# A change to a kernel

A Trainium2 kernel in raw Bass. Each change is traced through the code before it is run; then its result is given, and at the end why.

## The inputs

From the reference program:

~~~python
kernel_name = 'mk_perceiver_d4_seqx_r8_5e0c7f'
~~~

The reference program's inputs, by name, type and shape:

~~~text
x: float32 [128, 32, 128]
ctx_2048: float32 [128, 257, 256]
mask_BxS2_if0: int32 [128, 257]
L0_xattn_W_in: float32 [128, 128]
L0_xattn_b_in: float32 [128]
L0_xattn_g_res: float32 [128]
L0_xattn_g_init: float32 [256]
L0_attn_Wq: float32 [128, 128]
L0_attn_Wk: float32 [128, 32]
L0_attn_Wv: float32 [128, 32]
L0_attn_Wo: float32 [128, 128]
L0_ffn_w_q: float32 [128, 2048]
L0_ffn_bn_gamma: float32 [2048]
L0_ffn_bn_beta: float32 [2048]
L0_ffn_keys: float32 [8, 32, 2, 128]
L0_ffn_down_embed: float32 [1024, 128]
L0_ffn_up_embed: float32 [1024, 128]
L1_xattn_w_qkv: float32 [384, 128]
L1_xattn_w_proj: float32 [128, 128]
L1_xattn_b_proj: float32 [128]
L1_attn_W_in: float32 [128, 512]
L1_attn_conv_w: float32 [256, 1, 4]
L1_attn_W_x: float32 [256, 32]
L1_attn_W_dt: float32 [16, 256]
L1_attn_b_dt: float32 [256]
L1_attn_W_Bp: float32 [16, 256]
L1_attn_D_param: float32 [256]
L1_attn_W_out: float32 [256, 128]
L1_ffn_W_fc: float32 [512, 128]
L1_ffn_ln_w: float32 [512]
L1_ffn_ln_b: float32 [512]
L1_ffn_W_proj: float32 [128, 512]
L2_xattn_Wq: float32 [128, 1024]
L2_xattn_Wkv: float32 [256, 2048]
L2_xattn_null_kv: float32 [2, 64]
L2_xattn_Wout: float32 [1024, 128]
L2_xattn_ln_scale: float32 [128]
L2_xattn_ln_bias: float32 [128]
L2_attn_Wq: float32 [128, 128]
L2_attn_bq: float32 [128]
L2_attn_Wk: float32 [128, 128]
L2_attn_bk: float32 [128]
L2_attn_Wv: float32 [128, 128]
L2_attn_bv: float32 [128]
L2_attn_temperature: float32 [16, 1, 1]
L2_ffn_w1: float32 [512, 128]
L2_ffn_b1: float32 [512]
L2_ffn_w2: float32 [128, 512]
L2_ffn_b2: float32 [128]
L3_xattn_W_in: float32 [128, 128]
L3_xattn_b_in: float32 [128]
L3_xattn_g_res: float32 [128]
L3_xattn_g_init: float32 [256]
L3_attn_Wf: float32 [128, 1, 1]
L3_attn_Wi: float32 [128, 1, 1]
L3_attn_Wh: float32 [128, 1, 1]
L3_ffn_W_lin: float32 [128, 128]
L3_ffn_b_lin: float32 [128]
L3_ffn_gate_w: float32 [8, 128]
L3_ffn_left: float32 [8, 128, 4]
L3_ffn_right: float32 [8, 4, 128]
~~~

## The kernel

This version passes the check below. Parts that the changes do not touch are left out, as marked.

~~~python
from contextlib import ExitStack
import concourse.bass as bass
import numpy as np
from concourse import mybir
F32 = mybir.dt.float32
BF16 = mybir.dt.bfloat16
I32 = mybir.dt.int32
U32 = mybir.dt.uint32
ALU = mybir.AluOpType
ACT = mybir.ActivationFunctionType
X = mybir.AxisListType.X
XY = mybir.AxisListType.XY
ds = bass.ds
B, SEQ, D = 128, 32, 128
CTX, CD = 257, 256
P = 128
BT = P // SEQ
TILES = B * SEQ // P
HEADS = 16
G = 4
# ... lines 21 to 41 left out
    scale = 1.0 / np.sqrt(hd)
# ... lines 43 to 46 left out
    lag = np.where((k >= j) & (k // SEQ == j // SEQ), k - j, 0)
# ... lines 48 to 52 left out
        self.nc, self.dram, self.sems = nc, dram, []
# ... lines 54 to 60 left out
        self.psum = ctx.enter_context(nc.psum_tensor("psum", [P, 8, 512], F32))
    def c(self, name):
        return self.const[:, CONST_AT[name]:CONST_AT[name] + CONST_WIDTHS[name]]
    def sem(self, name):
        handle = self.nc.alloc_semaphore(name=name)
        self.sems.append(handle)
        return handle
# ... lines 68 to 72 left out
    def __init__(self, core, stage, name, S, bank, transposed=True, rms=False, pack=1):
        nc = core.nc
        self.core, self.nc, self.S, self.bank, self.rms, self.pack = core, nc, S, bank, rms, pack
        sb = lambda n, w: stage.enter_context(nc.sbuf_tensor(f"{name}_front_{n}_sb", [P, S, w], F32))
# ... lines 77 to 79 left out
            self.xnT = sb("xnT", P)
        self.moments, self.rstd_done, self.normed, self.turned, self.xnT_done = (
            core.sem(f"{name}_front_{n}") for n in ("moments", "rstd_done", "normed", "turned", "xnT_done"))
    def streams(self, only):
        return range(self.S) if only is None else range(only, only + 1)
    def dve_moments(self, dve, n, only=None):
        dve.drain()
        for s in self.streams(only):
            self.nc.vector.bn_stats(self.stats[:, s, :], self.core.x[:, ds(n + s, 1), :])
        dve.drain()
        for s in self.streams(only):
            self.nc.vector.bn_aggr(self.mv[:, s, :], self.stats[:, s, :]).then_inc(self.moments, 1)
    def pool_rstd(self, pool, n, only=None):
        streams = self.streams(only)
        lo, hi, count = streams[0], streams[-1] + 1, len(streams)
        var = self.mv[:, lo:hi, 1:2]
        column = lambda k: self.var[:, lo:hi, k:k + 1]
        spread_s = lambda t: t[:, :].rearrange("p (s a) -> p s a", a=1).to_broadcast([P, count, 1])
        eps, half = spread_s(self.core.eps), spread_s(self.core.half)
        pool.wait_ge(self.moments, n + hi)
        self.nc.gpsimd.tensor_tensor(column(0), var, eps, ALU.add)
        if self.rms:
            pool.drain()
            self.nc.gpsimd.tensor_tensor(column(1), column(0), eps, ALU.mult)
            pool.drain()
            self.nc.gpsimd.tensor_tensor(column(0), column(1), var, ALU.add)
        pool.drain()
        self.nc.gpsimd.tensor_tensor(self.rstd[:, lo:hi, :], column(0), half, ALU.pow).then_inc(self.rstd_done, count)
    def dve_normalise(self, dve, n, only=None):
        for s in self.streams(only):
            dve.wait_ge(self.rstd_done, n + s + 1)
            self.nc.vector.tensor_scalar(self.xn[:, s, :], self.core.x[:, ds(n + s, 1), :], self.mv[:, s, 0:1],
                                         self.rstd[:, s, :], ALU.subtract, ALU.mult).then_inc(self.normed, 1)
    def pe_transpose(self, pe, n, only=None):
        for s in self.streams(only):
            pe.wait_ge(self.normed, n + s + 1)
            self.nc.tensor.transpose(self.bank(s)[:, 0:P], self.xn[:, s, :],
                                     self.core.c("ident")).then_inc(self.turned, 1)
    def act_copy(self, act, n, only=None):
# ... lines 119 to 123 left out
def load(eng, items, sem):
    for dst, src in items:
        eng.dma_start(dst, src).then_inc(sem, 16)
    return 16 * len(items)
def add_to_x(core, t, update):
    return core.nc.vector.tensor_tensor(core.x[:, ds(t, 1), :], core.x[:, ds(t, 1), :], update, ALU.add)
def over_steps(eng, steps, step):
    with eng.Fori(0, steps - 1) as it:
        step(it, True)
    step(steps - 1, False)
# ... lines 134 to 143 left out
    nc, dram = core.nc, core.dram
    LOADS = 4
    with ExitStack() as st:
        sb = lambda n, shape, dt=F32: st.enter_context(nc.sbuf_tensor(f"start_{n}", shape, dt))
# ... lines 148 to 161 left out
        halves = sb("halves", [P, TILES])
# ... lines 163 to 259 left out
def depool_cross(core, name):
    nc, dram = core.nc, core.dram
    S, PACK = 8, 4
    with ExitStack() as st:
        sb = lambda n, shape, dt=F32: st.enter_context(nc.sbuf_tensor(f"{name}_{n}", shape, dt))
# ... lines 265 to 271 left out
        front = Front(core, st, name, S, lambda s: core.psum[:, s // PACK, s % PACK * P:s % PACK * P + P], rms=True,
                      pack=PACK)
        out = lambda u: core.psum[:, 2 + u, :].rearrange("p (s d) -> p s d", d=D)
        w_in, w_done, copied, patch_done, x_b_done, out_done, added = (core.sem(f"{name}_{n}") for n in (
            "w_in", "w_done", "copied", "patch_done", "x_b_done", "out_done", "added"))
        block = st.enter_context(nc.Block())
        U = S // PACK
# ... lines 279 to 288 left out
            def step(it, more):
                for u in range(U):
                    pool.wait_ge(out_done, it * U + u + 1)
                    nc.gpsimd.tensor_tensor(patch[:, 4 * u:4 * u + 4, :], core.ctx_n[:, ds(it * S + 4 * u, PACK), :], g4,
                                            ALU.mult).then_inc(patch_done, 1)
                for u in range(U):
                    pool.wait_ge(added, it * U + u + 1)
                    nc.gpsimd.tensor_tensor(x_b[:, 4 * u:4 * u + 4, :], core.x[:, ds(it * S + 4 * u, PACK), :], b4,
                                            ALU.add).then_inc(x_b_done, 1)
                if more:
                    front.pool_rstd(pool, (it + 1) * S)
# ... lines 300 to 312 left out
            def step(it, more):
                if more:
                    front.dve_moments(dve, (it + 1) * S)
                    dve.wait_ge(front.turned, (it + 1) * S)
                    front.dve_normalise(dve, (it + 1) * S)
                for u in range(U):
                    dve.wait_ge(out_done, (it + 1) * U + u + 1)
                    x = core.x[:, ds(it * S + 4 * u, PACK), :]
                    dve.wait_ge(x_b_done, it * U + u + 1)
                    nc.vector.tensor_tensor(x, x_b[:, 4 * u:4 * u + 4, :], out(u), ALU.add).then_inc(added, 1)
# ... lines 323 to 347 left out
    nc, dram = core.nc, core.dram
    W = 4
    with ExitStack() as st:
        sb = lambda n, shape, dt=F32: st.enter_context(nc.sbuf_tensor(f"{name}_{n}", shape, dt))
# ... lines 352 to 366 left out
        front = Front(core, st, name, W, bank_a)
# ... lines 368 to 389 left out
            def step(t, j, live):
                if live(3):
                    normalise(t - 3, (j - 3) % W)
                if live(-1):
                    front.pool_rstd(pool, t + 1 - (j + 1) % W, only=(j + 1) % W)
                if live(1):
                    mask(t - 1, (j - 1) % W)
# ... lines 397 to 400 left out
            def turn_copy(t, s):
                act.wait_ge(turned, t + 1)
                nc.scalar.copy(probT[:, s, :, :], bank_a(s).rearrange("p (b w) -> p b w", b=BT)).then_inc(probT_done, 1)
# ... lines 404 to 413 left out
            def step(t, j, live):
                if live(0):
                    front.act_copy(act, t - j, only=j)
                if live(3):
                    turn_copy(t - 3, (j - 3) % W)
                if live(0):
                    v_copy(t, j)
                if live(3):
                    mix_copy(t - 3, (j - 3) % W)
                if live(2):
                    exp(t - 2, (j - 2) % W)
# ... lines 425 to 475 left out
            def project(t, s):
                pe.wait_ge(front.xnT_done, t + 1)
                for f in range(4):
                    nc.tensor.matmul(bank_b(s)[:, f * P:(f + 1) * P], w_qk[:, f, :], front.xnT[:, s, :], start=True, stop=True)
                for b in range(BT):
                    for g in range(G):
                        last = nc.tensor.matmul(bank_a(s)[32 * g:32 * g + 32, b * 32:(b + 1) * 32],
                                                front.xnT[:, s, b * 32:(b + 1) * 32], w_v[:, g, :], start=True, stop=True)
                last.then_inc(projected, 1)
# ... lines 485 to 490 left out
            def turn(t, s):
                pe.wait_ge(normal, t + 1)
                for b in range(BT):
                    last = nc.tensor.transpose(bank_a(s)[:, b * P:(b + 1) * P],
                                               prob[:, s, b * G:(b + 1) * G, :].rearrange("p g k -> p (g k)"), core.c("ident"))
                last.then_inc(turned, 1)
# ... lines 497 to 508 left out
            def step(t, j, live):
                if live(0):
                    if live(4):
                        pe.wait_ge(added, t - 3)
                    front.pe_transpose(pe, t - j, only=j)
                if live(3):
                    turn(t - 3, (j - 3) % W)
                if live(0):
                    project(t, j)
                if live(3):
                    mix(t - 3, (j - 3) % W)
                    out(t - 3, (j - 3) % W)
                if live(1):
                    score(t - 1, (j - 1) % W)
            pe.wait_ge(w_in, 16 * (2 + G))
            pipelined(pe, W, -1, 4, step)
def product_key_experts(core, name):
    nc, dram = core.nc, core.dram
    H, K, TOP, KG = 8, 32, 8, 16
    E = K * K
    with ExitStack() as outer:
        keep = lambda n, shape, dt=F32: outer.enter_context(nc.sbuf_tensor(f"{name}_{n}", shape, dt))
# ... lines 531 to 536 left out
        S, RING = 2, 4
        sb = keep
# ... lines 539 to 545 left out
        bias = sb("bias", [P, S, H])
# ... lines 547 to 558 left out
        front = Front(core, outer, f"{name}2", S, lambda s: core.psum[:, 7, 0:P])
# ... lines 560 to 635 left out
        def _(dve):
# ... lines 637 to 641 left out
            def tops(s, groups):
                for g in groups:
                    ins = nc.vector.max(top[:, s, g, :], sims[:, s, g, :])
# ... lines 645 to 760 left out
def query_keys(core, name, w_sim, b_sim, down, up, experts_in):
    nc, dram = core.nc, core.dram
    S, KG, K = 4, 16, 32
    TOKENS = B * SEQ
    with ExitStack() as st:
        sb = lambda n, shape, dt=F32: st.enter_context(nc.sbuf_tensor(f"{name}_keys_{n}", shape, dt))
# ... lines 767 to 780 left out
        halves = sb("halves", [P, KG])
        front = Front(core, st, f"{name}1", S, None, transposed=False)
# ... lines 783 to 803 left out
        def _(dve):
# ... lines 805 to 818 left out
            for k in range(4):
                ins = nc.vector.tensor_tensor(spread_w[:, k * 512:(k + 1) * 512], w_q[:, k * 512:(k + 1) * 512],
# ... lines 821 to 871 left out
def context_attention(core, name):
    nc, dram = core.nc, core.dram
    KEYS = CTX + SEQ
    scale = 8 ** -0.5
    with ExitStack() as outer:
        keep = lambda n, shape, dt=F32: outer.enter_context(nc.sbuf_tensor(f"{name}_{n}", shape, dt))
# ... lines 878 to 883 left out
        w_in, v_sent = core.sem(f"{name}_w_in"), core.sem(f"{name}_v_sent")
# ... lines 885 to 987 left out
        def _(act):
            def exps(t, b):
                for g in range(G):
                    act.wait_ge(maxed, (t * BT + b) * G + g + 1)
                    ins = nc.scalar.activation(prob[:, b % 2, g, :], scores(g), ACT.Exp, bias=nmax[:, b % 2, g:g + 1],
                                               accum_out=total[:, b % 2, g:g + 1])
                ins.then_inc(exped, 1)
            def tile(t, before, last):
                for b in range(BT):
# ... lines 997 to 1001 left out
                    nc.scalar.copy(endT[:, b % 2, :, :], turned_end).then_inc(end_copied, 1)
            act.wait_ge(zeroed, 1)
# ... lines 1004 to 1043 left out
        def _(pe):
            def score(t, b):
                pe.wait_ge(k_in[b], (t + 1) * 16)
                pe.wait_ge(prepared, t * BT + b + 1)
                for g in range(G):
                    rows = slice(32 * g, 32 * g + 32)
                    ins = nc.tensor.matmul(scores(g), q_bd[rows, b % 2, :, :].rearrange("p j w -> p (j w)"),
                                           k_all[rows, b, :], start=True, stop=True)
                ins.then_inc(scored, 1)
            def turn(t, b):
                n = t * BT + b
                turns = lambda k: [nc.tensor.transpose(turned_bank(k)[:, g, :], prob[:, b % 2, g, k * P:(k + 1) * P],
                                                       core.c("ident")) for g in range(G)][-1]
                pe.wait_ge(copied1, n + 1)
                turns(1).then_inc(turned1, 1)
                pe.wait_ge(copied0, n + 1)
                turns(0).then_inc(turned0, 1)
                pe.wait_ge(end_copied, n + 1)
                pe.wait_ge(ended, n + 1)
                for s in range(2):
                    ins = nc.tensor.transpose(turned_end[:, s, :],
                                              end[:, b % 2, 2 * s:2 * s + 2, :].rearrange("p g k -> p (g k)"), core.c("ident"))
                ins.then_inc(turned_tail, 1)
            def project(t):
                nc.tensor.matmul(OUT, attnT[:, :], w_proj[:, :], start=True, stop=False)
                nc.tensor.matmul(OUT, core.ones[0:1, :], b_proj[:, :], start=False, stop=True).then_inc(out_done, 1)
            def mix_values(t, b, before):
# ... lines 1071 to 1086 left out
                for g in range(G):
                    ins = nc.tensor.matmul(mix(g), v_end[:, g % 2, b, g // 2, :], endT[:, b % 2, g // 2, :],
                                           start=False, stop=True)
                ins.then_inc(mixed, 1)
# ... lines 1091 to 1100 left out
            pe.sem_inc(scored, BT)
            pe.sem_inc(spread_out, 2)
            pe.sem_inc(mixed, 2)
            for done in (copied0, copied1, end_copied):
                pe.sem_inc(done, 1)
# ... lines 1106 to 1111 left out
def own_qkv(core, name, qT, kT, v, v_rows, v_sent, scale, w_in, w_proj, b_proj):
    nc, dram = core.nc, core.dram
    S, U = 8, 2
    with ExitStack() as st:
        w = st.enter_context(nc.sbuf_tensor(f"{name}_w", [D, 3 * D], F32))
        front = Front(core, st, name, S, lambda s: core.psum[:, s // 4, s % 4 * P:s % 4 * P + P], pack=4)
        made, q_done, kv_done = (core.sem(f"{name}_own_{n}") for n in ("made", "q_done", "kv_done"))
# ... lines 1119 to 1133 left out
        def _(act):
            with act.Fori(0, TILES // S) as it:
                front.act_copy(act, it * S)
                for u in range(U):
                    act.wait_ge(made, it * U + u + 1)
                    nc.scalar.activation(qT[:, ds(it * S + 4 * u, 4), :], tiles(core.psum[:, 2 + u, :]), ACT.Copy,
                                         scale=scale).then_inc(q_done, 1)
# ... lines 1141 to 1149 left out
        @block.tensor
        def _(pe):
            pe.wait_ge(w_in, 48)
            pe.sem_inc(q_done, U)
            with pe.Fori(0, TILES // S) as it:
                front.pe_transpose(pe, it * S)
                for u in range(U):
                    xnT = front.xnT[:, 4 * u:4 * u + 4, :].rearrange("p s w -> p (s w)")
                    pe.wait_ge(front.xnT_done, it * S + 4 * u + 4)
                    pe.wait_ge(q_done, it * U + u + 1)
                    nc.tensor.matmul(core.psum[:, 2 + u, :], w[:, 0:D], xnT, start=True, stop=True)
                    nc.tensor.matmul(core.psum[:, 4 + u, :], w[:, D:2 * D], xnT, start=True, stop=True)
                    for s in range(4):
                        last = nc.tensor.matmul(core.psum[:, 6 + u, s * P:(s + 1) * P], front.xnT[:, 4 * u + s, :],
                                                w[:, 2 * D:3 * D], start=True, stop=True)
# ... lines 1165 to 1343 stand in the diff
    C = H // P
    with ExitStack() as st:
        sb = lambda n, shape, dt=F32: st.enter_context(nc.sbuf_tensor(f"{name}_{n}", shape, dt))
        w_fc = sb("w_fc", [D, H])
        w_proj = sb("w_proj", [P, C, D])
        ln_w = sb("ln_w", [P, C])
        ln_b = sb("ln_b", [P, C])
        row = sb("row", [1, D])
        mass = sb("mass", [P, 2])
        limit = sb("limit", [P, 2, 2])
        low = sb("low", [P, H])
        h = sb("h", [P, S, H])
        hT = sb("hT", [P, S, C, P])
        h_stats, h_mv = sb("h_stats", [P, S, 6]), sb("h_mv", [P, S, 2])
        h_var, h_rstd = sb("h_var", [P, S, 1]), sb("h_rstd", [P, S, 1])
        bank_a = lambda s: core.psum[:, 2 * s, :]
        bank_b = lambda s: core.psum[:, 2 * s + 1, :]
        front = Front(core, st, name, S, bank_a)
        (w_in, masses, summed, w_done, row_made, row_done, wide, gelued, h_moments, h_rstd_done, h_normed, turned,
         hT_done, out_done, added) = (core.sem(f"{name}_{n}") for n in (
# ... lines 1364 to 1371 left out
        def _(pool):
            def step(it, more):
                n = it * S
                for s in range(S):
                    pool.wait_ge(h_moments, n + s + 1)
                    nc.gpsimd.tensor_tensor(h_var[:, s, :], h_mv[:, s, 1:2], core.eps[:, :], ALU.add)
                pool.drain()
                for s in range(S):
                    nc.gpsimd.tensor_tensor(h_rstd[:, s, :], h_var[:, s, :], core.half[:, :],
                                            ALU.pow).then_inc(h_rstd_done, 1)
                if more:
                    front.pool_rstd(pool, n + S)
# ... lines 1384 to 1386 left out
        def _(act):
            act.wait_ge(row_made, 1)
            nc.scalar.copy(row[:, :], core.psum[0:1, 6, 0:D]).then_inc(row_done, 1)
            with act.Fori(0, TILES // S) as it:
# ... lines 1391 to 1395 left out
                for s in range(S):
                    act.wait_ge(turned, n + s + 1)
                    nc.scalar.copy(hT[:, s, :, :], bank_a(s).rearrange("p (c w) -> p c w", c=C)).then_inc(hT_done, 1)
        @block.vector
        def _(dve):
# ... lines 1401 to 1420 left out
            def step(it, more):
                n = it * S
                for s in range(S):
                    dve.wait_ge(gelued, n + s + 1)
                    nc.vector.bn_stats(h_stats[:, s, :], h[:, s, :])
                dve.drain()
                for s in range(S):
                    nc.vector.bn_aggr(h_mv[:, s, :], h_stats[:, s, :]).then_inc(h_moments, 1)
                for s in range(S):
                    dve.wait_ge(h_rstd_done, n + s + 1)
                    nc.vector.tensor_scalar(h[:, s, :], h[:, s, :], h_mv[:, s, 0:1], h_rstd[:, s, :], ALU.subtract,
                                            ALU.mult).then_inc(h_normed, 1)
                if more:
                    front.dve_moments(dve, n + S)
                    front.dve_normalise(dve, n + S)
                for s in range(S):
                    dve.wait_ge(out_done, n + s + 1)
                    add_to_x(core, n + s, bank_b(s)[:, 0:D]).then_inc(added, 1)
# ... lines 1439 to 1442 left out
        def _(pe):
# ... lines 1444 to 1451 left out
            pe.sem_inc(added, S)
            pe.wait_ge(row_done, 1)
            with pe.Fori(0, TILES // S) as it:
                n = it * S
                front.pe_transpose(pe, n)
                for s in range(S):
                    pe.wait_ge(added, n + s + 1)
                    pe.wait_ge(front.xnT_done, n + s + 1)
                    nc.tensor.matmul(bank_b(s), front.xnT[:, s, :], w_fc[:, :], start=True, stop=True).then_inc(wide, 1)
                for s in range(S):
# ... lines 1462 to 1465 left out
                    last.then_inc(turned, 1)
# ... lines 1467 to 1472 left out
def wide_context_attention(core, name):
    with ExitStack() as outer:
        keep = lambda n, shape, dt=F32: outer.enter_context(core.nc.sbuf_tensor(f"{name}_{n}", shape, dt))
# ... lines 1476 to 1479 left out
        xnT = keep("xnT", [D, TILES, P])
# ... lines 1481 to 1485 left out
def fold_weights(core, name, m_h, u_h, w_null, v_null, last_rows):
    nc, dram = core.nc, core.dram
    F = 64
    with ExitStack() as st:
        sb = lambda n, shape, dt=F32: st.enter_context(nc.sbuf_tensor(f"{name}_{n}", shape, dt))
# ... lines 1491 to 1494 left out
        rows = sb("rows", [B, HEADS, D])
        rows_made, rows_done, rows_out = (core.sem(f"{name}_{n}") for n in ("rows_made", "rows_done", "rows_out"))
        qk_in, vo_in, diag_done, m_made, m_out, u_made, u_out, null_made = (core.sem(f"{name}_{n}") for n in (
# ... lines 1498 to 1569 left out
def transposed_tokens(core, name, xnT, w_null, null_tok):
    nc = core.nc
    S, U = 8, 2
    with ExitStack() as st:
        front = Front(core, st, name, S, lambda s: core.psum[:, s // 4, s % 4 * P:s % 4 * P + P], transposed=False, pack=4)
# ... lines 1575 to 1606 left out
def wide_attention(core, name, st, m_h, u_h, v_null, last_rows, xnT, null_tok):
    nc, dram = core.nc, core.dram
# ... lines 1609 to 1612 left out
    sb = lambda n, shape, dt=F32: st.enter_context(nc.sbuf_tensor(f"{name}_{n}", shape, dt))
# ... lines 1614 to 1636 left out
     lastT_done, mixed, mix_out, tail_in, out_done, z_copied, z_done, z_used) = (core.sem(f"{name}_{n}") for n in (
         "ln_in", "zeroed", "q_made", "q_out", "null_first", "null_rest", "scored", "maxed", "exped",
         "scaled", "turned", "probT_done", "lastT_done", "mixed", "mix_out", "tail_in", "out_done", "z_copied",
         "z_done", "z_used"))
# ... lines 1641 to 1722 left out
    def _(act):
        def exps(t, u):
            s = u % 2
            act.wait_ge(maxed, t * UNITS + u + 1)
            for g in range(2):
                ins = nc.scalar.activation(prob[:, s, g, :], scores(s)[:, g, :], ACT.Exp,
                                           bias=nmax[:, s, g:g + 1], accum_out=total[:, s, g:g + 1])
# ... lines 1730 to 1879 left out
def folded_attention(core, name):
    nc, dram = core.nc, core.dram
    S = 4
    CH = S * BT
    with ExitStack() as st:
        sb = lambda n, shape, dt=F32: st.enter_context(nc.sbuf_tensor(f"{name}_{n}", shape, dt))
# ... lines 1886 to 1889 left out
        bias = sb("bias", [P, 3 * D])
# ... lines 1891 to 1893 left out
        rows = sb("rows", [P, 2, 3, CH, SEQ])
# ... lines 1895 to 1905 left out
        front = Front(core, st, name, S, bank_a)
# ... lines 1907 to 1935 left out
                def step(it, more):
                    if more:
                        front.dve_moments(dve, (it + 1) * S)
                        dve.wait_ge(front.turned, (it + 1) * S)
                        front.dve_normalise(dve, (it + 1) * S)
                    for s in range(S):
                        dve.wait_ge(projected, it * S + s + 1)
                        nc.vector.tensor_tensor(qkv[:, ds(it * S + s, 1), :, :].rearrange("p t f d -> p (t f d)"),
                                                bank_b(s)[:, 0:3 * D], bias[:, :], ALU.add).then_inc(qkv_done, 1)
# ... lines 1945 to 2069 left out
def quantised_ffn(core, name):
    nc, dram = core.nc, core.dram
    S, H = 4, 512
    C = H // P
    ROUND = 1.5 * 2.0 ** 23
    with ExitStack() as st:
        sb = lambda n, shape, dt=F32: st.enter_context(nc.sbuf_tensor(f"{name}_{n}", shape, dt))
# ... lines 2077 to 2093 left out
        scale = sb("scale", [P, 2])
# ... lines 2095 to 2098 left out
        front = Front(core, st, name, S, bank_a, transposed=False)
# ... lines 2100 to 2120 left out
        def _(act):
            with act.Fori(0, TILES // S) as it:
# ... lines 2123 to 2126 left out
                for s in range(S):
                    act.wait_ge(wide, n + s + 1)
                    nc.scalar.activation(h[:, ds(n + s, 1), :], bank_b(s), ACT.Gelu,
                                         scale=scale[:, 0:1]).then_inc(gelued, 1)
# ... lines 2131 to 2256 left out
def min_gru(core, name):
    nc, dram = core.nc, core.dram
    S, U = 8, 2
    N = S // U * P
    with ExitStack() as st:
        sb = lambda n, shape, dt=F32: st.enter_context(nc.sbuf_tensor(f"{name}_{n}", shape, dt))
        w = sb("w", [D, 3])
        neg = sb("neg", [D, 3])
        soft = sb("soft", [P, U, 2, N])
# ... lines 2266 to 2272 left out
        bank = lambda s: core.psum[:, s // 4, s % 4 * P:s % 4 * P + P]
        front = Front(core, st, name, S, bank, pack=4)
        unit = lambda u: front.xnT[:, u * 4:u * 4 + 4, :].rearrange("p s w -> p (s w)")
        (w_in, signed, softs, diffs, gates, states, out_done) = (core.sem(f"{name}_{n}") for n in (
            "w_in", "signed", "softs", "diffs", "gates", "states", "out_done"))
# ... lines 2278 to 2307 left out
        def _(dve):
            dve.wait_ge(w_in, 16)
            nc.vector.tensor_scalar(neg[:, :], w[:, :], -1.0, None, ALU.mult)
            def step(it, more):
# ... lines 2312 to 2356 left out
def lora_experts(core, name):
    nc, dram = core.nc, core.dram
    S, E, R = 4, 8, 4
    with ExitStack() as st:
        sb = lambda n, shape, dt=F32: st.enter_context(nc.sbuf_tensor(f"{name}_{n}", shape, dt))
# ... lines 2362 to 2365 left out
        gate = sb("gate", [P, S, E])
# ... lines 2367 to 2375 left out
        front = Front(core, st, name, S, bank_a)
        (w_in, gated, shifted, exped, weighted, turned, narrowT_done, out_done) = (core.sem(f"{name}_{n}") for n in (
# ... lines 2378 to 2388 left out
        def _(act):
            with act.Fori(0, TILES // S) as it:
# ... lines 2391 to 2396 left out
                for s in range(S):
                    act.wait_ge(turned, n + s + 1)
                    nc.scalar.copy(narrowT[:, s, :], bank_a(s)[0:E * R, 0:P]).then_inc(narrowT_done, 1)
        @block.vector
        def _(dve):
            def step(it, more):
# ... lines 2403 to 2448 left out
        def _(pe):
            pe.wait_ge(w_in, 64)
            with pe.Fori(0, TILES // S) as it:
                n = it * S
                front.pe_transpose(pe, n)
                for s in range(S):
                    pe.wait_ge(front.xnT_done, n + s + 1)
                    nc.tensor.matmul(bank_a(s)[:, P:P + E + E * R], front.xnT[:, s, :], w_gate[:, :], start=True,
                                     stop=True).then_inc(gated, 1)
                for s in range(S):
                    pe.wait_ge(weighted, n + s + 1)
                    nc.tensor.transpose(bank_a(s)[0:E * R, 0:P],
                                        narrow[:, s, :, :].rearrange("p e r -> p (e r)"),
                                        core.c("ident")).then_inc(turned, 1)
# ... lines 2463 to 2468 left out
def finish(core):
    nc = core.nc
    stored = core.sem("stored")
# ... lines 2472 to 2478 left out
        core = Core(nc, dram, ctx)
# ... lines 2480 to 2499 left out
def layouts(v):
# ... lines 2501 to 2513 left out
    a["L0_ffn_w_q"] = v["L0_ffn_w_q"]
    a["L0_ffn_w_q_T"] = v["L0_ffn_w_q"].T.reshape(16, P, D).transpose(1, 0, 2)
    a["L0_ffn_keys"] = v["L0_ffn_keys"].transpose(3, 2, 0, 1).reshape(P, 16, 32)
    a["L0_ffn_gamma"] = v["L0_ffn_bn_gamma"].reshape(16, P).T
    a["L0_ffn_beta"] = v["L0_ffn_bn_beta"].reshape(16, P).T
    a["L0_ffn_down_T"] = v["L0_ffn_down_embed"].T
    a["L0_ffn_up"] = v["L0_ffn_up_embed"].reshape(8, P, D).transpose(1, 0, 2)
    a["ctx_T"] = v["ctx_2048"].transpose(0, 2, 1)
    qk_rows, v_by_half = np.split(v["L1_xattn_w_qkv"], [2 * D])
    a["L1_xattn_w_qkv_T"] = np.concatenate([qk_rows, v_by_half.reshape(2, 2, 32, D).transpose(1, 0, 2, 3).reshape(D, D)]).T
    a["L1_xattn_w_proj_T"] = v["L1_xattn_w_proj"].T
    a["L1_xattn_b_proj"] = v["L1_xattn_b_proj"].reshape(1, D)
    halves = lambda t: t.reshape(2, P, -1).transpose(1, 0, 2)
    a["L1_attn_W_in"] = v["L1_attn_W_in"].reshape(D, 4, P)
    a["L1_attn_W_x"] = halves(v["L1_attn_W_x"])
# ... lines 2529 to 2535 stand in the diff
    a["L1_ffn_W_proj_T"] = v["L1_ffn_W_proj"].T.reshape(4, P, D).transpose(1, 0, 2)
    a["L1_ffn_ln_w"] = v["L1_ffn_ln_w"].reshape(4, P).T
    a["L1_ffn_ln_b"] = v["L1_ffn_ln_b"].reshape(4, P).T
    F = 64
    heads = lambda w: w.reshape(-1, HEADS, F).transpose(2, 1, 0)
    a["L2_xattn_WqT"] = heads(v["L2_xattn_Wq"])
    a["L2_xattn_WkT"] = heads(v["L2_xattn_Wkv"][:, 0:HEADS * F])
    a["L2_xattn_WvT"] = heads(v["L2_xattn_Wkv"][:, HEADS * F:])
    a["L2_xattn_Wo"] = v["L2_xattn_Wout"].reshape(HEADS, F, D).transpose(1, 0, 2)
    a["L2_xattn_null_kv_T"] = v["L2_xattn_null_kv"].T
    a["L2_xattn_ln_scale"] = v["L2_xattn_ln_scale"].reshape(1, D)
    a["L2_xattn_ln_bias"] = v["L2_xattn_ln_bias"].reshape(1, D)
    a["L2_xattn_ctx_last_T"] = v["ctx_2048"][:, CTX - 1, :].T.reshape(2, P, B).transpose(1, 0, 2)
    a["L2_attn_Wqkv"] = np.concatenate([v[f"L2_attn_W{f}"] for f in "qkv"], axis=1)
# ... lines 2550 to 2567 left out
    dram = {k: nc.dram_tensor(f"{k}_dram", a.shape, mybir.dt.from_np(a.dtype), kind="ExternalInput").ap()
            for k, a in arrays.items()}
# ... lines 2570 to 2573 left out
~~~

## The check

Each version is built for the chip and then run in the instruction-level simulator with its race detector on. The run must end, and the outputs must be finite and agree with the reference within bounds. A version can fail by a data race, a semaphore race, a deadlock, NaN or inf, wrong values, a read of memory that it has not written, or a refusal by the build. The simulator fills memory that was never written with NaN and refuses most reads of bytes that still belong to an earlier tile.

## Change 1, to the kernel above

~~~diff
--- before.py
+++ after.py
@@ -1165,179 +1165,210 @@
                     last.then_inc(made, 1)
 def gated_scan(core, name):
     nc, dram = core.nc, core.dram
-    V, W, C, N = 2, 4, 2, 512
-    S = V * W
-    R = 16
+    W, C, N, R = 4, 2, 512, 16
+    STEPS = TILES // W
+    TAPS = 4
+    TOP = 1.0
     with ExitStack() as st:
         sb = lambda n, shape, dt=F32: st.enter_context(nc.sbuf_tensor(f"{name}_{n}", shape, dt))
         w_in = sb("w_in", [D, 2 * C, P])
-        w_x = sb("w_x", [P, C, 2 * R])
-        w_dt = sb("w_dt", [2 * R, C, P])
-        w_bp = sb("w_bp", [2 * R, C, P])
+        taps = sb("taps", [D, TAPS, C, P])
+        w_u = sb("w_u", [D, TAPS, C, P])
+        w_x = sb("w_x", [P, C, G, 2 * R])
+        w_low = sb("w_low", [P, P])
         w_out = sb("w_out", [P, C, D])
-        taps = sb("taps", [P, C, 4])
         b_dt = sb("b_dt", [P, C])
+        below = sb("below", [P, C])
         skip = sb("skip", [P, C])
-        conv = sb("conv", [P, V, C, N])
-        u = sb("u", [P, V, C, N])
-        z = sb("z", [P, V, C, N])
-        low = sb("low", [2 * R, V, N])
-        soft = sb("soft", [P, V, C, N])
-        dt = sb("dt", [P, V, C, N])
-        ub = sb("ub", [P, V, C, N])
-        y = sb("y", [P, V, C, N])
-        bank = lambda v, k: core.psum[:, 4 * v + k, :]
-        in_bank = (1, 2, 3, 0)
-        b_bank = (3, 0)
-        front = Front(core, st, name, S, lambda s: bank(s // W, 0)[:, s % W * P:(s % W + 1) * P], transposed=False)
-        xnT = sb("xnT", [D, V, N])
-        (wts_in, zeroed, in_done, conv_first, conv_done, u_done, low_made, low_done, dt_made, b_made, soft_done, y_done,
-         out_done) = (core.sem(f"{name}_{n}") for n in (
-             "wts_in", "zeroed", "in_done", "conv_first", "conv_done", "u_done", "low_made", "low_done", "dt_made",
-             "b_made", "soft_done", "y_done", "out_done"))
-        z_made, z_out, dt_read, added = (core.sem(f"{name}_{n}") for n in ("z_made", "z_out", "dt_read", "added"))
+        u = sb("u", [P, 3, C, N])
+        z = sb("z", [P, 3, C, N])
+        low = sb("low", [P, 2, N])
+        soft = sb("soft", [P, 2, C, N])
+        ub = sb("ub", [P, C, N])
+        y = sb("y", [P, 2, C, N])
+        xnT = sb("xnT", [D, 2, N])
+        x_bank, low_bank = core.psum[:, 0, :], core.psum[:, 1, :]
+        u_bank, z_bank, dt_bank = (lambda c, k=k: core.psum[:, k + c, :] for k in (2, 4, 6))
+        front = Front(core, st, name, W, lambda s: x_bank[:, s * P:(s + 1) * P], transposed=False)
+        (cleared, wts_in, scaled, u_made, u_done, z_made, z_done, low_made, low_done, dt_made, b_made, soft_in, soft_done,
+         ub_done, y_done, out_done, added) = (core.sem(f"{name}_{n}") for n in (
+             "cleared", "wts_in", "scaled", "u_made", "u_done", "z_made", "z_done", "low_made", "low_done", "dt_made",
+             "b_made", "soft_in", "soft_done", "ub_done", "y_done", "out_done", "added"))
         block = st.enter_context(nc.Block())
         seqs = lambda t: t.rearrange("p (b t) -> p b t", t=SEQ)
-        STEPS = TILES // S
+        within = lambda t: 0 <= t < STEPS
         @block.sync
         def _(sp):
-            sp.wait_ge(zeroed, 1)
-            load(sp, [(w_in[:, :, :], dram[f"{name}_W_in"]), (w_x[:, :, :], dram[f"{name}_W_x"]),
-                      (w_dt[0:R, :, :], dram[f"{name}_W_dt"]), (w_bp[R:2 * R, :, :], dram[f"{name}_W_Bp"]),
-                      (w_out[:, :, :], dram[f"{name}_W_out"]), (taps[:, :, :], dram[f"{name}_conv_w"]),
+            load(sp, [(w_in[:, :, :], dram[f"{name}_W_in"]),
+                      (taps[:, :, :, :].rearrange("p a c w -> p (a c w)"), dram[f"{name}_taps"].to_broadcast([D, TAPS * C * P])),
+                      (w_out[:, :, :], dram[f"{name}_W_out"]),
                       (b_dt[:, :], dram[f"{name}_b_dt"]), (skip[:, :], dram[f"{name}_D_param"])], wts_in)
+            load(sp, [(w_x[:, :, g, :], dram[f"{name}_W_x"]) for g in range(G)], wts_in)
+            sp.wait_ge(cleared, 1)
+            for c in range(C):
+                load(sp, [(w_low[32 * c:32 * c + R, :], dram[f"{name}_W_dt"][:, c, :]),
+                          (w_low[64 + 32 * c + R:96 + 32 * c, :], dram[f"{name}_W_Bp"][:, c, :])], wts_in)
+        WEIGHTS = 16 * (5 + G + 2 * C)
         @block.gpsimd
         def _(pool):
-            nc.gpsimd.memset(w_dt[:, :, :], 0.0)
-            nc.gpsimd.memset(w_bp[:, :, :], 0.0).then_inc(zeroed, 1)
-            with pool.Fori(0, STEPS) as it:
-                front.pool_rstd(pool, it * S)
+            nc.gpsimd.memset(w_low[:, :], 0.0).then_inc(cleared, 1)
+            front.pool_rstd(pool, 0)
+            pool.wait_ge(wts_in, WEIGHTS)
+            for a in range(TAPS):
+                nc.gpsimd.tensor_tensor(w_u[:, a, :, :], w_in[:, 0:C, :], taps[:, a, :, :], ALU.mult)
+            nc.gpsimd.tensor_scalar(below[:, :], b_dt[:, :], -1.0, TOP, ALU.mult, ALU.add).then_inc(scaled, 1)
+            for t in range(1, STEPS):
+                front.pool_rstd(pool, t * W)
         @block.scalar
         def _(act):
-            act.wait_ge(wts_in, 128)
-            with act.Fori(0, STEPS) as it:
-                for v in range(V):
-                    act.wait_ge(front.turned, it * S + (v + 1) * W)
-                    nc.scalar.copy(xnT[:, v, :], bank(v, 0)).then_inc(front.xnT_done, 1)
-                n = it * V * C
-                for v in range(V):
-                    for c in range(C):
-                        act.wait_ge(in_done, n + v * C + c + 1)
-                        nc.scalar.activation(conv[:, v, c, :], bank(v, 1 + c), ACT.Copy,
-                                             scale=taps[:, c, 3:4]).then_inc(conv_first, 1)
-                for v in range(V):
-                    act.wait_ge(z_made, it * V + v + 1)
-                    for c in range(C):
-                        ins = nc.scalar.activation(z[:, v, c, :], bank(v, in_bank[C + c]), ACT.Silu)
-                    ins.then_inc(z_out, 1)
-                for v in range(V):
-                    for c in range(C):
-                        act.wait_ge(conv_done, n + v * C + c + 1)
-                        nc.scalar.activation(u[:, v, c, :], conv[:, v, c, :], ACT.Silu).then_inc(u_done, 1)
-                for v in range(V):
-                    act.wait_ge(low_made, it * V + v + 1)
-                    nc.scalar.copy(low[:, v, :], bank(v, 0)[0:2 * R, :]).then_inc(low_done, 1)
-                for v in range(V):
-                    for c in range(C):
-                        act.wait_ge(dt_read, n + v * C + c + 1)
-                        nc.scalar.activation(soft[:, v, c, :], bank(v, 1 + c), ACT.Abs, bias=b_dt[:, c:c + 1])
+            def turn_copy(t):
+                act.wait_ge(front.turned, (t + 1) * W)
+                nc.scalar.copy(xnT[:, t % 2, :], x_bank).then_inc(front.xnT_done, 1)
+            def low_copy(t):
+                act.wait_ge(low_made, t + 1)
+                nc.scalar.copy(low[:, t % 2, :], low_bank).then_inc(low_done, 1)
+            def shortfall(t):
+                if t >= 2:
+                    act.wait_ge(y_done, t - 1)
+                for c in range(C):
+                    act.wait_ge(dt_made, t * C + c + 1)
+                    nc.scalar.activation(soft[:, t % 2, c, :], dt_bank(c), ACT.Relu, scale=-1.0,
+                                         bias=below[:, c:c + 1]).then_inc(soft_in, 1)
+            def softplus(t):
+                both = soft[:, t % 2, :, :]
                 act.drain()
-                for v in range(V):
-                    nc.scalar.activation(soft[:, v, :, :], soft[:, v, :, :], ACT.Exp, scale=-1.0)
+                nc.scalar.activation(both, both, ACT.Exp, scale=-1.0, bias=TOP)
                 act.drain()
-                for v in range(V):
-                    nc.scalar.activation(soft[:, v, :, :], soft[:, v, :, :], ACT.Ln, bias=1.0).then_inc(soft_done, 1)
+                nc.scalar.activation(both, both, ACT.Ln, bias=1.0).then_inc(soft_done, 1)
+            def gates(t):
+                if t >= 3:
+                    act.wait_ge(y_done, t - 2)
+                for c in range(C):
+                    act.wait_ge(u_made, t * C + c + 1)
+                    nc.scalar.activation(u[:, t % 3, c, :], u_bank(c), ACT.Silu).then_inc(u_done, 1)
+                for c in range(C):
+                    act.wait_ge(z_made, t * C + c + 1)
+                    nc.scalar.activation(z[:, t % 3, c, :], z_bank(c), ACT.Silu).then_inc(z_done, 1)
+            act.wait_ge(scaled, 1)
+            for t in range(-1, STEPS + 2):
+                if within(t - 2):
+                    shortfall(t - 2)
+                if within(t - 1):
+                    low_copy(t - 1)
+                if within(t + 1):
+                    turn_copy(t + 1)
+                if within(t - 2):
+                    softplus(t - 2)
+                if within(t):
+                    gates(t)
         @block.vector
         def _(dve):
-            dve.wait_ge(wts_in, 128)
-            def step(it, more):
-                n = it * V * C
-                for v in range(V):
-                    for tap in range(3):
-                        lag = 3 - tap
-                        for c in range(C):
-                            if tap == 0:
-                                dve.wait_ge(conv_first, n + v * C + c + 1)
-                            nc.vector.scalar_tensor_tensor(
-                                seqs(conv[:, v, c, :])[:, :, lag:], seqs(bank(v, 1 + c))[:, :, 0:SEQ - lag],
-                                taps[:, c, tap:tap + 1], seqs(conv[:, v, c, :])[:, :, lag:], ALU.mult, ALU.add)
-                        dve.drain()
-                    dve.sem_inc(conv_done, C)
-                for v in range(V):
-                    for c in range(C):
-                        dve.wait_ge(dt_made, n + v * C + c + 1)
-                        nc.vector.tensor_scalar(dt[:, v, c, :], bank(v, 1 + c), b_dt[:, c:c + 1], 0.0,
-                                                ALU.add, ALU.max).then_inc(dt_read, 1)
-                    for c in range(C):
-                        dve.wait_ge(b_made, n + v * C + c + 1)
-                        nc.vector.tensor_tensor(ub[:, v, c, :], u[:, v, c, :], bank(v, b_bank[c]), ALU.mult)
-                    dve.drain()
-                if more:
-                    front.dve_moments(dve, (it + 1) * S)
-                    front.dve_normalise(dve, (it + 1) * S)
-                for v in range(V):
-                    dve.wait_ge(soft_done, it * V + v + 1)
-                    nc.vector.tensor_tensor(dt[:, v, :, :], dt[:, v, :, :], soft[:, v, :, :], ALU.add)
-                    dve.drain()
-                    nc.vector.tensor_scalar(dt[:, v, :, :], dt[:, v, :, :], 1e-4, 1.0, ALU.max, ALU.min)
-                    dve.drain()
-                    nc.vector.tensor_scalar(dt[:, v, :, :], dt[:, v, :, :], -1.0, 1.0, ALU.mult, ALU.add)
-                    dve.drain()
-                    nc.vector.memset(dt[:, v, :, :].rearrange("p c (b t) -> p (c b) t", t=SEQ)[:, :, 0:1], 0.0)
-                    dve.drain()
-                    for c in range(C):
-                        nc.vector.tensor_tensor_scan(y[:, v, c, :], dt[:, v, c, :], ub[:, v, c, :], 0.0, ALU.mult, ALU.add)
-                    dve.drain()
-                    for c in range(C):
-                        nc.vector.scalar_tensor_tensor(y[:, v, c, :], u[:, v, c, :], skip[:, c:c + 1], y[:, v, c, :],
-                                                       ALU.mult, ALU.add)
-                    dve.drain()
-                    nc.vector.tensor_tensor(y[:, v, :, :], y[:, v, :, :], z[:, v, :, :], ALU.mult).then_inc(y_done, 1)
-                for v in range(V):
-                    dve.wait_ge(out_done, it * V + v + 1)
-                    x = core.x[:, ds(it * S + v * W, W), :]
-                    nc.vector.tensor_tensor(x, x, bank(v, 3).rearrange("p (t w) -> p t w", w=D),
-                                            ALU.add).then_inc(added, 1)
+            def driven(t):
+                for c in range(C):
+                    dve.wait_ge(b_made, t * C + c + 1)
+                    ins = nc.vector.tensor_tensor(ub[:, c, :], u[:, t % 3, c, :], u_bank(c), ALU.mult)
+                    ins.then_inc(ub_done, 1)
+            def scan(t):
+                a, out = soft[:, t % 2, :, :], y[:, t % 2, :, :]
+                dve.wait_ge(soft_done, t + 1)
+                nc.vector.tensor_scalar(a, a, 1e-4, 1.0, ALU.max, ALU.min)
+                dve.drain()
+                nc.vector.tensor_scalar(a, a, -1.0, 1.0, ALU.mult, ALU.add)
+                dve.drain()
+                nc.vector.memset(a.rearrange("p c (b t) -> p (c b) t", t=SEQ)[:, :, 0:1], 0.0)
+                dve.drain()
+                for c in range(C):
+                    nc.vector.tensor_tensor_scan(out[:, c, :], a[:, c, :], ub[:, c, :], 0.0, ALU.mult, ALU.add)
+                dve.drain()
+                for c in range(C):
+                    nc.vector.scalar_tensor_tensor(out[:, c, :], u[:, t % 3, c, :], skip[:, c:c + 1], out[:, c, :],
+                                                   ALU.mult, ALU.add)
+                dve.drain()
+                dve.wait_ge(z_done, (t + 1) * C)
+                nc.vector.tensor_tensor(out, out, z[:, t % 3, :, :], ALU.mult).then_inc(y_done, 1)
+            def add(t):
+                dve.wait_ge(out_done, t + 1)
+                x = core.x[:, t * W:(t + 1) * W, :]
+                nc.vector.tensor_tensor(x, x, x_bank.rearrange("p (t w) -> p t w", w=D), ALU.add).then_inc(added, 1)
             front.dve_moments(dve, 0)
             front.dve_normalise(dve, 0)
-            over_steps(dve, STEPS, step)
+            dve.wait_ge(wts_in, WEIGHTS)
+            for t in range(-1, STEPS + 4):
+                if within(t - 4):
+                    add(t - 4)
+                if within(t - 2):
+                    driven(t - 2)
+                if within(t + 2):
+                    front.dve_moments(dve, (t + 2) * W)
+                    dve.wait_ge(front.turned, (t + 2) * W)
+                    front.dve_normalise(dve, (t + 2) * W)
+                if within(t - 2):
+                    scan(t - 2)
         @block.tensor
         def _(pe):
-            pe.wait_ge(wts_in, 128)
-            pe.sem_inc(added, V)
-            with pe.Fori(0, STEPS) as it:
-                n = it * V * C
-                front.pe_transpose(pe, it * S)
-                for v in range(V):
-                    pe.wait_ge(added, it * V + v + 1)
-                    pe.wait_ge(front.xnT_done, it * V + v + 1)
-                    for m in range(2 * C):
-                        ins = nc.tensor.matmul(bank(v, in_bank[m]), w_in[:, m, :], xnT[:, v, :], start=True, stop=True)
-                        if m < C:
-                            ins.then_inc(in_done, 1)
-                    ins.then_inc(z_made, 1)
-                for v in range(V):
-                    pe.wait_ge(z_out, it * V + v + 1)
-                    pe.wait_ge(u_done, n + v * C + C)
+            def reduce(t):
+                pe.wait_ge(u_done, (t + 1) * C)
+                for c in range(C):
+                    last = nc.tensor.matmul(low_bank, w_x[:, c, :, :].rearrange("p g r -> p (g r)"), u[:, t % 3, c, :],
+                                            start=(c == 0), stop=(c == C - 1))
+                last.then_inc(low_made, 1)
+            def turn(t):
+                if t >= 1:
+                    pe.wait_ge(front.xnT_done, t)
+                if t >= 5:
+                    pe.wait_ge(added, t - 4)
+                front.pe_transpose(pe, t * W)
+            def convolve(t):
+                pe.wait_ge(front.xnT_done, t + 1)
+                if t >= 2:
+                    pe.wait_ge(ub_done, (t - 1) * C)
+                for c in range(C):
+                    for lag in range(TAPS):
+                        last = nc.tensor.matmul(seqs(u_bank(c))[:, :, lag:], w_u[:, TAPS - 1 - lag, c, :],
+                                                seqs(xnT[:, t % 2, :])[:, :, 0:SEQ - lag], start=(lag == 0),
+                                                stop=(lag == TAPS - 1))
+                    last.then_inc(u_made, 1)
+            def gate(t):
+                for c in range(C):
+                    nc.tensor.matmul(z_bank(c), w_in[:, C + c, :], xnT[:, t % 2, :], start=True, stop=True).then_inc(z_made, 1)
+            def widen(t):
+                pe.wait_ge(low_done, t + 1)
+                if t >= 1:
+                    pe.wait_ge(soft_in, t * C)
+                if t + 1 < STEPS:
+                    pe.wait_ge(u_done, (t + 2) * C)
+                for c in range(C):
+                    rows = slice(32 * c, 32 * c + 32)
+                    nc.tensor.matmul(dt_bank(c), w_low[rows, :], low[rows, t % 2, :], start=True, stop=True).then_inc(dt_made, 1)
+                for c in range(C):
+                    rows = slice(64 + 32 * c, 96 + 32 * c)
+                    nc.tensor.matmul(u_bank(c), w_low[rows, :], low[rows, t % 2, :], start=True, stop=True).then_inc(b_made, 1)
+            def project(t):
+                pe.wait_ge(y_done, t + 1)
+                for k in range(W):
                     for c in range(C):
-                        last = nc.tensor.matmul(bank(v, 0)[0:2 * R, :], w_x[:, c, :], u[:, v, c, :], start=(c == 0),
-                                                stop=(c == C - 1))
-                    last.then_inc(low_made, 1)
-                for v in range(V):
-                    pe.wait_ge(low_done, it * V + v + 1)
-                    for c in range(C):
-                        nc.tensor.matmul(bank(v, 1 + c), w_dt[:, c, :], low[:, v, :], start=True,
-                                         stop=True).then_inc(dt_made, 1)
-                    for c in range(C):
-                        nc.tensor.matmul(bank(v, b_bank[c]), w_bp[:, c, :], low[:, v, :], start=True,
-                                         stop=True).then_inc(b_made, 1)
-                for v in range(V):
-                    pe.wait_ge(y_done, it * V + v + 1)
-                    for t in range(W):
-                        for c in range(C):
-                            last = nc.tensor.matmul(bank(v, 3)[:, t * P:(t + 1) * P], y[:, v, c, t * P:(t + 1) * P],
-                                                    w_out[:, c, :], start=(c == 0), stop=(c == C - 1))
-                    last.then_inc(out_done, 1)
+                        last = nc.tensor.matmul(x_bank[:, k * P:(k + 1) * P], y[:, t % 2, c, k * P:(k + 1) * P],
+                                                w_out[:, c, :], start=(c == 0), stop=(c == C - 1))
+                last.then_inc(out_done, 1)
+            pe.wait_ge(wts_in, WEIGHTS)
+            pe.wait_ge(scaled, 1)
+            for t in range(-1, STEPS + 3):
+                if within(t - 1):
+                    reduce(t - 1)
+                if within(t + 1):
+                    turn(t + 1)
+                if within(t):
+                    convolve(t)
+                if within(t - 3):
+                    if t + 1 < STEPS:
+                        pe.wait_ge(front.xnT_done, t + 2)
+                    project(t - 3)
+                if within(t):
+                    if t >= 1:
+                        pe.wait_ge(z_done, t * C)
+                    gate(t)
+                if within(t - 1):
+                    widen(t - 1)
 def ternary_ffn(core, name):
     nc, dram = core.nc, core.dram
     S, H = 4, 512
@@ -2529,7 +2560,7 @@
     a["L1_attn_W_dt"] = v["L1_attn_W_dt"].reshape(16, 2, P)
     a["L1_attn_W_Bp"] = v["L1_attn_W_Bp"].reshape(16, 2, P)
     a["L1_attn_W_out"] = halves(v["L1_attn_W_out"])
-    a["L1_attn_conv_w"] = halves(v["L1_attn_conv_w"].reshape(2 * P, 4))
+    a["L1_attn_taps"] = v["L1_attn_conv_w"].reshape(2 * P, 4).T.reshape(1, 4 * 2 * P)
     a["L1_attn_b_dt"] = v["L1_attn_b_dt"].reshape(2, P).T
     a["L1_attn_D_param"] = v["L1_attn_D_param"].reshape(2, P).T
     a["L1_ffn_W_fc_T"] = v["L1_ffn_W_fc"].T
~~~

### Trace

**Step 1. Hunks.**
- Setup: TILES = 128·32/128 = 32, W = 4, so STEPS = 8. The two-way V split goes. The buffers now include `w_u`, a replicated `w_x`, a packed `w_low`, `below`, three-slot `u` and `z`, two-slot `low`, `soft`, `y` and `xnT`, and single `ub`.
- PSUM: `x_bank` 0, `low_bank` 1, `u_bank` 2-3, `z_bank` 4-5, `dt_bank` 6-7.
- Semaphores: 17 handles and 17 names in matching order.
- sync, gpsimd, scalar, vector and tensor programs are rewritten as unrolled pipelines.
- Layout: `_conv_w` becomes `_taps`, shape [1, 1024].

**Step 2. Weights.** Is the count right? The loads number 5, then G = 4, then 2·C = 4, so 13·16 = 208 = `WEIGHTS`. `w_low` is cleared first (`sp.wait_ge(cleared, 1)`). W_dt then goes to rows 0-15 and 32-47, and W_Bp to rows 80-95 and 112-127. `w_x` repeats four times, so `low` holds four 32-row copies, and each row slice meets its weights with zeros elsewhere. Taps are ordered (a, c, p), matching `taps[:, a, :, :]`. `w_u` and `below` are written by Pool, and the last of those instructions increments `scaled`, which PE and ACT wait on. The names and bytes are all in place.

**Step 3. Arithmetic.** Does the new softplus agree? `soft` = relu(1 − b − d), then exp(1 − soft) = exp(min(d+b, 1)), then ln(1 + ·). At the cap it gives 1.313, which `ALU.min` 1.0 clips anyway, so the clipped value is unchanged. Convolution: lag 0 with `start=True` writes the whole bank, and lags 1 to 3 accumulate on columns `lag:` with tap 3−lag. Each is 512 columns or fewer into one bank. The values agree.

**Step 4. Front.** `dve_normalise(t+2)` overwrites `xn` after `dve.wait_ge(front.turned, (t + 2) * W)`, that is, after transposes 0..t+1. `rstd` is rewritten only after new moments, which follow a DVE drain. These are closed.

**Step 5. Banks 1 to 7.**
- Bank 1: reduce(t) follows widen(t−1), which waited `low_done` ≥ t. Ordered.
- Banks 2-3: widen waits `u_done` (t+2)·2 before its B matmuls, so at t = 0 it waits for 4, meaning convolve(1) has been read. Does widen(0) then overwrite u(0)'s bank safely? Convolve(1) stands before widen(0) and its result was read by gates(1). Convolve(2) then waits `ub_done` ≥ 2, driven(0). Ordered.
- Banks 4-5: `z_done` ≥ t·C. Banks 6-7: `soft_in` ≥ t·C. Ordered.
- The four K=32 row tiles write four different banks, so no two row tiles meet in one bank.

**Step 6. SBUF slots.**
- `u[t%3]` and `z[t%3]`: gates(t) waits `y_done` ≥ t−2, so scan(t−3) is over.
- `soft[t%2]`: `y_done` ≥ t−1 covers scan(t−2).
- `y[t%2]`: scan(t) runs in DVE trip t+2, which opens with add(t−2), waiting `out_done` ≥ t−1; project(t−2) has read it.
- `xnT` and `low`: the producer matmul stands after the old reader on PE, and matmuls complete in program order.
- `ub`: both users are on DVE, with drains inside `scan` before the read.

**Step 7. Progress.** Middle trip, t = 4. DVE add(0) needs project(0) of PE trip 3, which needs scan(0) of DVE trip 2 and `xnT_done` ≥ 5 from ACT trip 3. PE turn(5) in trip 4 needs `added` ≥ 1, which add(0) at the head of DVE trip 4 gives. DVE's wait `turned` ≥ 24 comes after it. ACT shortfall(2) needs widen(2) of PE trip 3. No cycle appears.

**Step 8. Bank 0, steady state.** It holds both the transposes and the projected output. Can project(k) overwrite project(k−1) before add(k−1) has read it?
- PE trip 4: `turn(5)` waits `added` ≥ 1 before project(1). Safe.
- PE trip 6: `turn(7)` waits `added` ≥ 3 before project(3). Safe.
- After each of those, `pe.wait_ge(front.xnT_done, t + 2)` covers ACT's copy.

**Step 9. Bank 0, trip 7.** `within(8)` is false, so no turn and no `added` wait; `t + 1 < STEPS` is false as well. Project(4) must follow add(3). Convolve(7) in the same trip waits `ub_done` ≥ (7−1)·2 = 12, the last increment of driven(5). In DVE trip 7 add(3) stands before driven(5), and the DVE queue is strict FIFO. Ordered, though indirectly.

**Step 10. Bank 0, trip 8.** Only reduce(7), project(5) and widen(7) remain, in that order. The waits PE meets after project(4) are:
- trip 7: `z_done` ≥ 14, `low_done` ≥ 7, `soft_in` ≥ 12, `u_done` ≥ 16;
- trip 8: `u_done` ≥ 16, then `y_done` ≥ 6.

The `y_done` value 6 comes from scan(5), the end of DVE trip 7. Add(4) is the first instruction of DVE trip 8, after that increment. ACT's side gives nothing either: gates(7) waits `y_done` ≥ 5 and shortfall(5) waits `y_done` ≥ 4, both earlier than add(4). Nothing orders add(4)'s read of `x_bank` before project(5)'s `start=True` writes to the same columns.

**Step 11. Size of the window.** The same `y_done` increment releases project(5) on PE while DVE goes on to add(4). Project(4) is issued in trip 7 after `y_done` ≥ 5, so its result is probably waiting already. Add(4) reads 512 columns of bank 0 while PE writes them. That is a write-after-read with no edge, and also a TensorE write against a VectorE read in one bank and quadrant, which the Trainium skill's PSUM page says hardware does not arbitrate and must be guarded by semaphore.

**Step 12. The rest of the tail.** Trip 9: project(6) waits `y_done` ≥ 7 from DVE trip 8, while add(5) is in trip 9. Trip 10: project(7) waits `y_done` ≥ 8, while add(6) is in trip 10. The same gap repeats twice. `added` is waited on only in `turn`, whose last call is turn(7).

**Step 13. Weighing.** Earlier accesses are ordered, the arithmetic agrees, and no cycle shows. The missing order between add(4) and project(5) holds on every schedule. Wrong values could follow, but the race detector should report the unordered access to PSUM bank 0 first. The forecast is a data race in the pipeline's drain.

Verdict before the run: it fails with a data race (chance of passing: 5 in 100).

### Result

The version failed with a data race.

~~~text
PsumBankConflict: PSUM bank conflict (core 0): PE WRITE(psum) and the earlier DVE READ(psum) both use PSUM bank 0, partitions 0-31, and nothing orders them: the earlier instruction is DVE instruction #3781 and engine PE is only synchronized with DVE instructions through #3780.
Prior Instruction I-6564 : DVE TensorTensor wait:S[L1_attn_out_done]>=5 out=[dt.float32@x_sb_set+2048:[[4096, 128], [1, 512]]] in=[dt.float32@x_sb_set+2048:[[4096, 128], [1, 512]], dt.float32@psum_set:[[4096, 128], [1, 512]]] op=AluOpType.add  update:S[L1_attn_added]++1
Current Instruction I-6910 :  PE Matmult wait:S[L1_attn_y_done]>=6 out=[dt.float32@psum_set:[[4096, 128], [1, 128]]] in=[dt.float32@L1_attn_w_out_set:[[256, 128], [1, 128]], dt.float32@L1_attn_y_set+1024:[[2048, 128], [1, 128]]] start_tensor_calc=True stop_tensor_calc=False tile_size=(128, 128) tile_position=(0, 0) 
~~~

## Trying a fix

Step 10 found it: the PE write with `L1_attn_y_done` >= 6 is project(5), and the DVE read with `L1_attn_out_done` >= 5, #3781, is add(4), in bank 0. `project` itself must wait for `added`, which also covers project(6) and project(7) of step 12.

~~~diff
--- before.py
+++ after.py
@@ -1346,4 +1346,6 @@
             def project(t):
                 pe.wait_ge(y_done, t + 1)
+                if t >= 1:
+                    pe.wait_ge(added, t)
                 for k in range(W):
                     for c in range(C):
~~~

Project(t) now follows add(t-1) for every t from 1, so all bank 0 writes in the drain are ordered. The new risk is a cycle, but add(t-1) opens DVE trip t+3 and needs only project(t-1) of the PE trip before. In trips 4 to 6 `turn` already waits for the same count. The run had reached add(4), so little code remains in which a hidden fault could show. Chance of passing: 93 in 100.

The patched version failed with a data race.

~~~text
PsumBankConflict: PSUM bank conflict (core 0): PE WRITE(psum) and the earlier DVE READ(psum) both use PSUM bank 2, partitions 0-31, and nothing orders them: the earlier instruction is DVE instruction #3782 and engine PE is only synchronized with DVE instructions through #3781. Two engines may not access one 2048-byte PSUM bank within the same 32-partition quadrant at the same time, reads included and whether or not their bytes overlap (here partitions 0-127 on DVE and 0-127 on PE): the bank is one single-ported RAM per partition and the hardware does not arbitrate. On trn2 the NEFF runs to completion and NRT reports TRAINIUM_NC_ERROR_TYPE_PSUM_COLLISION (NRT_EXEC_COMPLETED_WITH_ERR, code 1004), a colliding read can return corrupted data and a colliding Activation or DVE write is mostly dropped; measured for every pairing of a PE write, an Activation read or write and a DVE read or write in one block, clean across quadrants and across banks. Order the two with a semaphore wait, or put them on different banks. (neuron-cc's scheduler fences such pairs, in a pass concourse does not run; 
~~~

### A second try, on top of the first

The first fault is gone: PE is now synchronized through DVE #3781, add(4). The patch did not touch a second gap, which it had hidden. The message is cut before naming the instructions. DVE #3782, next after add(4), is by that count the c = 0 multiply of driven(6), reading `u_bank(0)`, bank 2. The PE write is the first B matmul of widen(7) in trip 8. For earlier t, widen(t) was safe only because convolve(t+1) stood before it and waited `ub_done` >= t·C. Convolve(8) does not exist, so widen(7) waits only for `low_done` >= 8, `soft_in` >= 14 and older counts. Step 5 traced only the early trips. The change's `widen` must itself wait for `ub_done` >= t·C, which for t = 7 is 14, the last increment of driven(6), and covers bank 3 too.

~~~diff
--- before.py
+++ after.py
@@ -1336,4 +1336,5 @@
                 if t >= 1:
                     pe.wait_ge(soft_in, t * C)
+                    pe.wait_ge(ub_done, t * C)
                 if t + 1 < STEPS:
                     pe.wait_ge(u_done, (t + 2) * C)
~~~

Every B write now follows driven(t-1)'s reads of banks 2 and 3. For t up to 6 the wait repeats what convolve(t+1) already required. For t = 7, driven(6) needs only add(4) and widen(6), whose PE work stands before widen(7), so no cycle forms. Banks 1 and 6-7 have their own waits, banks 4-5 get no write after gate(7), and bank 0 is covered by the first patch. A fault in later values remains the main risk. Chance of passing: 92 in 100.

The patched version passed the check.

The run confirms both new waits together; the patched version was not run on a chip, and the `ub_done` wait was not tried alone. The patch cures both races and keeps the pipeline. For t = 7 it gives up an overlap: `widen(7)`'s `dt_bank` matmuls also wait for `driven(6)`, which a wait before the B loop would avoid. "Little code remains in which a hidden fault could show" was false: `widen(7)` still followed. "Step 5 traced only the early trips" holds only for banks 2-3.

## Why change 1 failed

The deciding rule, from the Trainium skill's PSUM page, is that two engines on one bank and quadrant must be guarded by a semaphore. It says that the hardware does not arbitrate: such a collision raises an error and spoils reads.

Before the change, PE waited `pe.wait_ge(added, it * V + v + 1)` before the in-projection of every loop trip, and the output matmuls stood after it on PE. That wait ran in the last trip as in the first.

The second fault breaks the same rule in banks 2-3, where `u_bank` holds both the convolution and the B product. A wait that a later tile's stage makes protects an overwrite only while that stage still runs. Once no later tile follows, some other wait that stands before the overwrite on its engine must give the order, and a wait in the overwriting stage itself runs with it unless a condition such as `t + 1 < STEPS` skips it.

On a chip the sums could come out wrong whenever the accesses overlap; this version was not run there.

The trace in hindsight. Steps 9 to 11 decided the first fault, and the first message confirms the pair and the order.

Step 5 is false for banks 2-3: "Ordered" fails at t = 7, and `t + 1 < STEPS` skips the `u_done` wait there as well. The `y_done` ≥ 6 that PE has by then comes from DVE trip 7, before `driven(6)`. Step 13's "Earlier accesses are ordered" holds only for accesses before the reported pair; `driven(6)` follows `add(4)` on DVE and `widen(7)` follows `project(5)` on PE.

The steady-state closures of Step 8 recount correctly.

To carry over. When a loop becomes an unrolled software pipeline with `within(...)` guards, list for each bank which wait orders its overwrite and check that it still runs in the last trips, where the stage holding it has stopped.
